# A change to a kernel

A Trainium2 kernel in Tile for eight cores. Each change is traced through the code before it is run; then its result is given, and at the end why.

## The inputs

From the reference program:

~~~python
kernel_name = 'mk_conv_attn_hybrid_d2_conv_nchw256_r2_5ba38e'
~~~

The reference program's inputs, by name, type and shape, before any split over the cores:

~~~text
x: bfloat16 [2, 128, 32, 32]
L0_conv_wq: bfloat16 [128, 128]
L0_conv_bq: bfloat16 [128]
L0_conv_wk: bfloat16 [128, 128]
L0_conv_bk: bfloat16 [128]
L0_conv_wv: bfloat16 [128, 128]
L0_conv_bv: bfloat16 [128]
L0_conv_gamma: bfloat16 [128]
L0_conv_beta: bfloat16 [128]
L1_attn_Wqkv: bfloat16 [128, 3072]
L1_attn_bqkv: bfloat16 [3072]
L1_attn_W0: bfloat16 [1024, 128]
L1_attn_b0: bfloat16 [128]
L1_ffn_Wr: bfloat16 [128, 8]
L1_ffn_br: bfloat16 [8]
L1_ffn_W1: bfloat16 [8, 128, 256]
L1_ffn_b1: bfloat16 [8, 256]
L1_ffn_W2: bfloat16 [8, 256, 128]
L1_ffn_b2: bfloat16 [8, 128]
L1_ffn_gamma: bfloat16 [128]
L1_ffn_beta: bfloat16 [128]
~~~

## The kernel

This version passes the check below. Parts that the changes do not touch are left out, as marked.

~~~python
from contextlib import ExitStack
import numpy as np
import ml_dtypes
import concourse.bass as bass
from concourse import mybir
F32 = mybir.dt.float32
BF = mybir.dt.bfloat16
F16 = mybir.dt.float16
AX = mybir.AxisListType
ALU = mybir.AluOpType
ACT = mybir.ActivationFunctionType
GROUPS = [list(range(8))]
SCALE = 128 ** -0.5
# ... lines 14 to 27 left out
    return mask.astype(ml_dtypes.bfloat16)
def spans(base, third):
    r0 = -(-(base - third) // 3)
    r1 = (base + 1023 - third) // 3
    return r0, r1 - r0 + 1, 3 * r0 + third - base
def gather(tc, dst, src):
    with tc.collective(replica_groups=GROUPS, shared_outs=[dst], sems=1) as cc:
        inc = cc.remote_dma_broadcast_einops(dst, src, remote_sem=cc.sems[0], repeat="R p f -> S p R f")
        cc.wait_inc(cc.sems[0], inc, acquire=[dst])
def kernel(tc, ins, outs):
    nc = tc.nc
    ET = mybir.EngineType
    pid = nc.partition_id()
    qb = pid % 4
    img = pid // 4
    t_mask = nc.inline_tensor(conv_mask(), name="t_mask")
    tab_np = np.concatenate(
        [
            np.eye(128, dtype=np.float32),
            np.kron(np.eye(32), np.full((4, 4), 0.25)).astype(np.float32),
            np.eye(128).astype(ml_dtypes.bfloat16).view(np.float32),
            np.eye(128, dtype=np.float16).view(np.float32),
        ],
        axis=1,
    )
    t_tab = nc.inline_tensor(tab_np, name="t_tab")
    cls = np.zeros((3, 384), np.float16)
    cls[(1 + np.arange(384)) % 3, np.arange(384)] = 1
    t_cls = nc.inline_tensor(cls, name="t_cls")
    two = np.kron(np.eye(2), np.ones((1, 256))).astype(ml_dtypes.bfloat16)
    t_two = nc.inline_tensor(two, name="t_two")
# ... lines 59 to 68 stand in the diff
            return pss.tile([128, 2048], dt, name=name, tag="s")
        def small(name, dt=F32):
            return psm.tile([128, 512 if dt is F32 else 1024], dt, name=name, tag="m")
        xt = cst.tile([128, 1024], BF, name="xt")
        xv = ins["x"][0].rearrange("c h w -> c (h w)")
        nc.sync.dma_start(out=xt[:, 0:512], in_=xv[:, 0:512])
        nc.scalar.dma_start(out=xt[:, 512:1024], in_=xv[:, 512:1024])
        wq = cst.tile([128, 128], BF, name="wq")
        wk = cst.tile([128, 128], BF, name="wk")
# ... lines 78 to 96 stand in the diff
        wqkv = cst.tile([128, 3, 128, 8], BF, name="wqkv")
        nc.sync.dma_start(out=wqkv[:].rearrange("c t d h -> c (t d h)"), in_=ins["L1_attn_Wqkv"][:, :])
        bqkv = cst.tile([128, 3, 8], BF, name="bqkv")
        nc.sync.dma_start(out=bqkv[:], in_=ins["L1_attn_bqkv"][:].rearrange("(t d h) -> d t h", t=3, h=8))
        w0 = cst.tile([128, 8, 128], BF, name="w0")
        nc.sync.dma_start(out=w0[:], in_=ins["L1_attn_W0"][:, :].rearrange("(d h) o -> d h o", h=8))
        b0b = cst.tile([128, 128], BF, name="b0b")
        nc.sync.dma_start(out=b0b[:], in_=ins["L1_attn_b0"][:].partition_broadcast(128))
        clsm = cst.tile([3, 384], F16, name="clsm")
        nc.sync.dma_start(out=clsm[:], in_=t_cls[:, :])
        w1 = cst.tile([128, 8, 256], BF, name="w1")
        nc.sync.dma_start(out=w1[:], in_=ins["L1_ffn_W1"][:, :, :].rearrange("e d f -> d e f"))
        w2 = cst.tile([128, 8, 2, 128], BF, name="w2")
# ... lines 110 to 117 stand in the diff
        nc.sync.dma_start(out=b2[:], in_=ins["L1_ffn_b2"][:, :])
        wr = cst.tile([128, 8], BF, name="wr")
        nc.sync.dma_start(out=wr[:], in_=ins["L1_ffn_Wr"][:, :])
        brb = cst.tile([128, 8], BF, name="brb")
        nc.sync.dma_start(out=brb[:], in_=ins["L1_ffn_br"][:].partition_broadcast(128))
# ... lines 123 to 132 stand in the diff
        nc.gpsimd.tensor_copy(xqb[:], xt[:, bass.ds(qb * 256, 256)])
        ltm = cst.tile([128, 3, 2048], F16, name="ltm")
        ones16 = cst.tile([128, 1], F16, name="ones16")
        nc.vector.memset(ones16[:], 1.0)
        nc.gpsimd.memset(ltm[:].rearrange("c t m -> c (t m)").bitcast(F32), 0.0)
        wh = cst.tile([128, 3, 128], BF, name="wh")
        nc.gpsimd.tensor_copy(wh[:].unsqueeze(3), wqkv[:, :, :, bass.ds(pid, 1)])
        bh = cst.tile([128, 3], BF, name="bh")
        nc.gpsimd.tensor_copy(bh[:].unsqueeze(2), bqkv[:, :, bass.ds(pid, 1)])
        w0h = cst.tile([128, 128], BF, name="w0h")
# ... lines 143 to 150 stand in the diff
        wv16 = cst.tile([128, 3, 128], F16, name="wv16")
        bw16 = cst.tile([3, 128], F16, name="bw16")
# ... lines 153 to 167 stand in the diff
        mv = cst.tile([128, 2], F32, name="mv")
        nc.vector.bn_aggr(mv[:], st[:].rearrange("p a b -> p (a b)"))
        nc.vector.scalar_tensor_tensor(mv[:, 1:2], mv[:, 0:1], mv[:, 0:1], mv[:, 1:2], ALU.mult, ALU.add)
        gs_ps = small("gs_ps")
        nc.tensor.matmul(gs_ps[:, 0:2], lhsT=grp_t, rhs=mv[:], start=True, stop=True)
        gs = cst.tile([128, 2], F32, name="gs")
        nc.vector.tensor_copy(gs[:], gs_ps[:, 0:2])
        gv = cst.tile([128, 4], F32, name="gv")
        nc.vector.scalar_tensor_tensor(gv[:, 0:1], gs[:, 0:1], gs[:, 0:1], gs[:, 1:2], ALU.mult, ALU.subtract)
        rs = cst.tile([128, 1], F32, name="rs")
        nc.scalar.activation(gv[:, 1:2], gv[:, 0:1], ACT.Ln, bias=eps5[:], scale=-1.0)
        nc.scalar.activation(rs[:], gv[:, 1:2], ACT.Exp, scale=-0.5)
        def masked(t, hf):
            sl = slice(hf * 512, hf * 512 + 512)
            nc.tensor.matmul(s_t[t][:, sl], lhsT=idbf, rhs=mask[:, t, sl], start=True, stop=False)
# ... lines 183 to 228 stand in the diff
            nc.scalar.activation(p16[:, t, :], s_t[t][:], ACT.Exp, bias=sm[:, t, 0:1], accum_out=sm[:, t, 1:2])
        def pdiag(t):
# ... lines 231 to 247 stand in the diff
                    o_ps[t],
                    lhsT=v16[:, kt, :],
                    rhs=pt16[:, t, kt * 128 : kt * 128 + 128],
# ... lines 251 to 280 stand in the diff
        nc.scalar.activation(bq[:, 0:1], bmv[:, 1:2], ACT.Ln, bias=eps5[:])
        nc.scalar.activation(bq[:, 1:2], bq[:, 0:1], ACT.Exp, scale=-0.5)
        nc.vector.tensor_scalar(bq[:, 2:3], bmv[:, 0:1], fc32[:, 0:1], -1.0, ALU.mult, ALU.mult)
# ... lines 284 to 295 stand in the diff
        ls = cst.tile([128, 2, 6], F32, name="ls")
        lmv = cst.tile([128, 2, 2], F32, name="lmv")
        for t in range(2):
            nc.tensor.matmul(xT_ps[t], lhsT=x1[:, t, :], rhs=id32, start=False, stop=True)
        for t in range(2):
            nc.vector.bn_stats(ls[:, t, :], xT_ps[t])
        for t in range(2):
            nc.vector.bn_aggr(lmv[:, t, :], ls[:, t, :])
        lr = cst.tile([128, 2, 2], F32, name="lr")
# ... lines 305 to 357 stand in the diff
        q16 = cst.tile([128, 2, 1024], F16, name="q16")
        k16 = cst.tile([128, 2, 1024], F16, name="k16")
        u16 = cst.tile([128, 4, 4, 128], BF, name="u16")
        md = cst.tile([128, 8, 128], F16, name="md")
        nm = cst.tile([128, 16], F32, name="nm")
        den = cst.tile([128, 16], F32, name="den")
        at = cst.tile([128, 16, 3], F32, name="at")
        dj = cst.tile([128, 128], F16, name="dj")
        pe16 = [cst.tile([128, 1024], F16, name=f"pe16_{i}") for i in range(4)]
        def q_evac(b, t, ps):
            r0, n, n0 = spans(1024 * b, t)
            nc.scalar.activation(q16[:, b, n0 : n0 + 3 * n - 2 : 3], ps[:, 0:n], ACT.Identity, bias=bh32[:, t : t + 1])
        def k_evac(b, t, ps):
# ... lines 371 to 376 stand in the diff
            nc.tensor.matmul(ps[:, 0:n], lhsT=wh[:, t, :], rhs=ltf[:, r0 : r0 + n], start=True, stop=True)
        for t in range(3):
            m0 = (t - 1) % 3
            n = len(range(m0, 2048, 3))
            r0 = 1365 + (1 + m0) // 3
            nc.gpsimd.tensor_copy(ltm[:, t, m0 : m0 + 3 * n - 2 : 3], ltf[:, r0 : r0 + n])
        tiles = [(half, b, b * 8 + 2 * i + half) for half in range(2) for b in range(2) for i in range(4)]
        sc = [None] * 16
        u_ps = [None] * 4
        def score(k):
            _, b, tl = tiles[k]
            lo = (tl - b * 8) * 128
            sc[k] = big(f"sc{k}")
            for hf in range(2):
                sl = slice(hf * 512, hf * 512 + 512)
                nc.tensor.matmul(sc[k][:, sl], lhsT=k16[:, b, lo : lo + 128], rhs=q16[:, b, sl], start=True, stop=True)
        def value(k):
            g, i = k // 4, k % 4
            tl = tiles[k][2]
            if i == 0:
                u_ps[g] = small(f"u_ps{g}")
            dst = u_ps[g][:, i * 128 : i * 128 + 128]
            for t in range(3):
                nc.tensor.matmul(dst, lhsT=ltm[:, t, tl * 128 : tl * 128 + 128], rhs=wv16[:, t, :], start=t == 0, stop=t == 2)
        def vmax2(k):
            nc.vector.tensor_reduce(nm[:, k : k + 1], sc[k][:], axis=AX.X, op=ALU.max, negate=True)
        def exp2(k):
            nc.scalar.activation(pe16[k % 4][:], sc[k][:], ACT.Exp, bias=nm[:, k : k + 1], accum_out=den[:, k : k + 1])
        def own(k):
            _, b, tl = tiles[k]
            lo = (tl - b * 8) * 128
            return pe16[k % 4][:, lo : lo + 128]
        e_ps = [None] * 4
        def pick(k):
            g, i = k // 4, k % 4
            nc.gpsimd.tensor_tensor(md[:, k % 8, :], own(k), id16, ALU.mult)
        def picked(g):
            e_ps[g] = small(f"e_ps{g}")
# ... lines 415 to 425 stand in the diff
            nc.vector.tensor_tensor(at[:, g0 : g0 + 4, 1], e_ps[g][:, 0:4], at[:, g0 : g0 + 4, 0], ALU.mult)
            nc.gpsimd.tensor_tensor(
                send[half][:, b * 4 : b * 4 + 4, :],
                u16[:, g, :, :],
                at[:, g0 : g0 + 4, 1:2].to_broadcast([128, 4, 128]),
                ALU.mult,
            )
        def weigh_last(k):
            nc.vector.reciprocal(at[:, k, 0:1], den[:, k : k + 1])
            nc.vector.scalar_tensor_tensor(dj[:], own(k), 1.0, id16, ALU.mult, ALU.mult, accum_out=at[:, k, 1:2])
        def deliver(k):
            nc.vector.tensor_scalar(
                send[1][:, k - 8, :], u16[:, 3, k - 12, :], at[:, k, 0:1], at[:, k, 1:2], ALU.mult, ALU.mult
            )
        def exchange(half):
            with tc.collective(replica_groups=GROUPS, shared_outs=[recv[half][:]], sems=1) as cc:
                inc = cc.remote_dma_broadcast_einops(
                    recv[half][:], send[half][:], remote_sem=cc.sems[0], rearrange="R p S f -> S p R f"
                )
                cc.wait_inc(cc.sems[0], inc, acquire=[recv[half][:]])
        kk = [big(f"kk{i}") for i in range(3)]
        kp = [kk[i // 2][:, i % 2 * 512 : i % 2 * 512 + 512] for i in range(6)]
        def kproj(i):
            proj(2048 + 1024 * (i // 3), i % 3, kp[i])
        qp = []
        def qproj(i):
            qp.append(small(f"qp{i}"))
            proj(1024 * (i // 3), i % 3, qp[i])
        for i in (0, 1):
            kproj(i)
        qproj(0)
        kproj(2)
# ... lines 458 to 464 stand in the diff
            if i + 2 < 6:
                qproj(i + 2)
            if i == 2:
# ... lines 468 to 481 stand in the diff
            if k in (5, 9, 13):
                picked(k // 4 - 1)
            for j in after.get(k, ()):
# ... lines 485 to 496 stand in the diff
            deliver(k)
        weigh_last(15)
# ... lines 499 to 584 stand in the diff
        for e in range(6):
            expert(e)
            if e == 0:
                nc.vector.tensor_reduce(lg[:], pls[:].rearrange("p (i r) e -> p i e r", i=2), axis=AX.X, op=ALU.add)
                nc.vector.tensor_reduce(rt[:, 0:2], lg[:], axis=AX.X, op=ALU.max)
                nc.vector.tensor_tensor(lg[:], lg[:], rt[:, 0:2].unsqueeze(2).to_broadcast([128, 2, 8]), ALU.subtract)
                nc.scalar.activation(th[:, 0, :], lg[:].rearrange("p a b -> p (a b)"), ACT.Tanh, scale=0.5)
        nc.vector.tensor_scalar(th[:, 1, :], th[:, 0, :], -1.0, 1.0, ALU.mult, ALU.add)
        nc.vector.reciprocal(th[:, 2, :], th[:, 1, :])
        ex = cst.tile([128, 2, 8], F32, name="ex")
# ... lines 595 to 629 stand in the diff
            src = w2[:, e, :, :].rearrange("p a b -> p (a b)")
            dst = w2s[:, e, :, :].rearrange("p a b -> p (a b)")
            if e == 2:
                nc.scalar.mul(dst, src, rw[:, 3, e : e + 1])
            elif e == 7:
                nc.gpsimd.tensor_scalar(dst, src, rw[:, 3, e : e + 1], None, ALU.mult)
            else:
                nc.vector.tensor_scalar(dst, src, rw[:, 3, e : e + 1], None, ALU.mult)
        nc.scalar.preload_act_table_set("natural_log_exp_and_others")
        b2j = cst.tile([8, 8], F32, name="b2j")
        b2c = cst.tile([8, 1], F32, name="b2c")
        b2s = cst.tile([8, 128], BF, name="b2s")
        nc.vector.scalar_tensor_tensor(b2j[:], rw[0:8, 3, :], 1.0, tab[0:8, 0:8], ALU.mult, ALU.mult, accum_out=b2c[:])
        nc.vector.tensor_scalar(b2s[:], b2[:], b2c[:], None, ALU.mult)
        lso = cst.tile([128, 2, 6], F32, name="lso")
        lmo = cst.tile([128, 2, 2], F32, name="lmo")
# ... lines 646 to 677 stand in the diff
            )
~~~

## The check

Each version is built for the chip and then run in the instruction-level simulator with its race detector on. The run must end, and the outputs must be finite and agree with the reference within bounds. A version can fail by a data race, a semaphore race, a deadlock, NaN or inf, wrong values, a read of memory that it has not written, or a refusal by the build. The simulator fills memory that was never written with NaN and refuses most reads of bytes that still belong to an earlier tile. Tile gives a tile its slot at its first write; tiles of one tag take their slots in the order in which the code first writes them, while other ready work may be reordered; a deadlock over slots is found when the kernel is built.

## Change 1, to the kernel above

~~~diff
--- before.py
+++ after.py
@@ -59,10 +59,11 @@
     with (
         tc.sbuf_pool(name="cst", bufs=1) as cst,
         tc.manual_schedule(engines={ET.PE, ET.DVE, ET.Activation, ET.Pool}),
+        ExitStack() as rest,
         ExitStack() as banks,
     ):
+        psm = rest.enter_context(tc.psum_pool(name="psm", bufs=2))
         pss = banks.enter_context(tc.psum_pool(name="pss", bufs=3))
-        psm = banks.enter_context(tc.psum_pool(name="psm", bufs=2))
         def big(name):
             return pss.tile([128, 1024], F32, name=name, tag="s")
         def bigh(name, dt):
@@ -78,19 +79,19 @@
         wv = cst.tile([128, 128], BF, name="wv")
         nc.scalar.dma_start(out=wq[:], in_=ins["L0_conv_wq"][:, :])
         nc.scalar.dma_start(out=wk[:], in_=ins["L0_conv_wk"][:, :])
-        nc.scalar.preload_act_table_set("natural_log_exp_and_others")
         tab = cst.tile([128, 384], F32, name="tab")
         nc.sync.dma_start(out=tab[:], in_=t_tab[:, :])
         id32 = tab[:, 0:128]
         grp_t = tab[:, 128:256]
         idbf = tab[:, 256:320].bitcast(BF)
         id16 = tab[:, 320:384].bitcast(F16)
+        nc.scalar.dma_start(out=wv[:], in_=ins["L0_conv_wv"][:, :])
+        nc.scalar.preload_act_table_set("natural_log_exp_and_others")
         mask = cst.tile([128, 2, 1024], BF, name="mask")
         nc.sync.dma_start(
             out=mask[:].rearrange("p t k -> p (t k)"),
             in_=t_mask[bass.ds(qb, 1), :, :].rearrange("o p f -> (o p) f"),
         )
-        nc.sync.dma_start(out=wv[:], in_=ins["L0_conv_wv"][:, :])
         colv = cst.tile([128, 3], BF, name="colv")
         for i, nme in enumerate(("L0_conv_bq", "L0_conv_gamma", "L0_conv_beta")):
             nc.gpsimd.dma_start(out=colv[:, i : i + 1], in_=ins[nme][:].rearrange("(c o) -> c o", o=1))
@@ -110,8 +111,6 @@
         nc.sync.dma_start(out=w2[:], in_=ins["L1_ffn_W2"][:, :, :].rearrange("e (k f) d -> f e k d", k=2))
         b1r = cst.tile([2, 8, 128], BF, name="b1r")
         nc.sync.dma_start(out=b1r[:], in_=ins["L1_ffn_b1"][:, :].rearrange("e (k f) -> k e f", k=2))
-        b1cb = cst.tile([128, 3, 2], BF, name="b1cb")
-        nc.sync.dma_start(out=b1cb[:], in_=ins["L1_ffn_b1"][5:8, :].rearrange("e (k f) -> f e k", k=2))
         twot = cst.tile([2, 512], BF, name="twot")
         nc.sync.dma_start(out=twot[:], in_=t_two[:, :])
         b2 = cst.tile([8, 128], BF, name="b2")
@@ -123,10 +122,14 @@
         fcol = cst.tile([128, 2], BF, name="fcol")
         nc.sync.dma_start(out=fcol[:, 0:1], in_=ins["L1_ffn_gamma"][:].rearrange("(c o) -> c o", o=1))
         nc.sync.dma_start(out=fcol[:, 1:2], in_=ins["L1_ffn_beta"][:].rearrange("(c o) -> c o", o=1))
+        zw = cst.tile([128, 512], BF, name="zw")
+        nc.vector.memset(zw[:], 0.0)
         eps5 = cst.tile([128, 1], F32, name="eps5")
         nc.vector.memset(eps5[:], 1e-5)
         ones32 = cst.tile([128, 1], F32, name="ones32")
         nc.vector.memset(ones32[:], 1.0)
+        one8 = cst.tile([128, 8], F32, name="one8")
+        nc.vector.memset(one8[:], 1.0)
         ones8 = cst.tile([8, 128], BF, name="ones8")
         nc.vector.memset(ones8[:], 1.0)
         xqb = cst.tile([128, 256], BF, name="xqb")
@@ -143,8 +146,8 @@
         nc.gpsimd.tensor_copy(w0h[:].unsqueeze(1), w0[:, bass.ds(pid, 1), :])
         bh32 = cst.tile([128, 3], F32, name="bh32")
         nc.gpsimd.tensor_copy(bh32[:], bh[:])
-        b1c = cst.tile([128, 3, 2], F32, name="b1c")
-        nc.gpsimd.tensor_copy(b1c[:], b1cb[:])
+        bhs = cst.tile([128, 3], F32, name="bhs")
+        nc.gpsimd.tensor_scalar(bhs[:], bh[:], SCALE, None, ALU.mult)
         x1b = cst.tile([128, 2, 128], F32, name="x1b")
         mine = cst.tile([128, 256], F16, name="mine")
         lt = cst.tile([128, 8, 256], F16, name="lt")
@@ -153,15 +156,13 @@
         s_t = [big("s0"), big("s1")]
         def warm(n, dst):
             for _ in range(n):
-                nc.tensor.matmul(dst, lhsT=xt[:, 0:128], rhs=xt[:, 0:512], start=True, stop=True)
+                nc.tensor.matmul(dst, lhsT=zw[:, 0:128], rhs=zw[:], start=True, stop=True)
         def fill(n, dst):
             for _ in range(n):
-                nc.tensor.matmul(dst, lhsT=idbf, rhs=idbf, start=True, stop=True)
-        warm(3, s_t[1][:, 0:512])
+                nc.tensor.matmul(dst, lhsT=zw[:, 0:128], rhs=zw[:, 0:128], start=True, stop=True)
+        warm(8, s_t[1][:, 0:512])
         gt_ps = small("gt_ps")
         nc.tensor.matmul(gt_ps[:, 0:128], lhsT=wq[:], rhs=wk[:], start=True, stop=True)
-        gt32 = cst.tile([128, 128], F32, name="gt32")
-        nc.scalar.copy(gt32[:], gt_ps[:, 0:128])
         st = cst.tile([128, 2, 6], F32, name="st")
         nc.vector.bn_stats(st[:, 0, :], xt[:, 0:512])
         nc.vector.bn_stats(st[:, 1, :], xt[:, 512:1024])
@@ -183,46 +184,53 @@
         bg_ps = small("bg_ps")
         nc.tensor.matmul(bg_ps[:, 0:1], lhsT=wk[:], rhs=colv[:, 0:1], start=True, stop=True)
         bg = cst.tile([128, 2], F32, name="bg")
+        xqn = cst.tile([128, 256], F32, name="xqn")
+        nc.vector.tensor_scalar(xqn[:], xqb[:], gs[:, 0:1], None, ALU.subtract)
         nc.vector.tensor_copy(bg[:, 0:1], bg_ps[:, 0:1])
+        gt32 = cst.tile([128, 128], F32, name="gt32")
+        nc.scalar.mul(gt32[:], gt_ps[:, 0:128], rs[:])
+        nc.vector.tensor_tensor(bg[:, 1:2], bg[:, 0:1], rs[:], ALU.mult)
         warm(2, s_t[1][:, 0:512])
         masked(0, 0)
+        g_ps = [small(f"g_ps{t}")[:, 0:128] for t in range(2)]
+        for t in range(2):
+            nc.tensor.matmul(g_ps[t], lhsT=gt32[:], rhs=xqn[:, t * 128 : t * 128 + 128], start=True, stop=True)
         masked(0, 1)
-        xqn = cst.tile([128, 256], F32, name="xqn")
-        nc.vector.tensor_scalar(xqn[:], xqb[:], gs[:, 0:1], rs[:], ALU.subtract, ALU.mult)
-        g_ps = small("g_ps")
-        nc.tensor.matmul(g_ps[:, 0:256], lhsT=gt32[:], rhs=xqn[:], start=True, stop=True)
-        nc.vector.tensor_tensor(bg[:, 1:2], bg[:, 0:1], rs[:], ALU.mult)
         masked(1, 0)
         masked(1, 1)
-        g_hi = cst.tile([128, 256], F16, name="g_hi")
-        g_lo = cst.tile([128, 256], F16, name="g_lo")
-        gd = cst.tile([128, 256], F32, name="gd")
-        nc.vector.tensor_scalar(g_hi[:], g_ps[:, 0:256], bg[:, 0:1], rs[:], ALU.add, ALU.mult)
-        nc.vector.tensor_scalar(gd[:], g_hi[:], bg[:, 1:2], None, ALU.subtract)
-        nc.vector.scalar_tensor_tensor(g_lo[:], g_ps[:, 0:256], rs[:], gd[:], ALU.mult, ALU.subtract)
-        for g in (g_hi, g_lo):
-            for t in range(2):
-                for hf in range(2):
-                    sl = slice(hf * 512, hf * 512 + 512)
-                    nc.tensor.matmul(
-                        s_t[t][:, sl], lhsT=g[:, t * 128 : t * 128 + 128], rhs=xt[:, sl], start=False, stop=g is g_lo
-                    )
-        wvt_ps = small("wvt_ps", BF)
+        g_hi = cst.tile([128, 2, 128], F16, name="g_hi")
+        g_lo = cst.tile([128, 2, 128], F16, name="g_lo")
+        gd = cst.tile([128, 2, 128], F32, name="gd")
+        nc.vector.tensor_scalar(g_hi[:, 0, :], g_ps[0], bg[:, 0:1], rs[:], ALU.add, ALU.mult)
+        nc.scalar.activation(g_hi[:, 1, :], g_ps[1], ACT.Identity, bias=bg[:, 1:2], scale=rs[:])
+        for t in range(2):
+            nc.vector.tensor_scalar(gd[:, t, :], g_hi[:, t, :], bg[:, 1:2], None, ALU.subtract)
+            nc.vector.scalar_tensor_tensor(g_lo[:, t, :], g_ps[t], rs[:], gd[:, t, :], ALU.mult, ALU.subtract)
+        wvt_ps = bigh("wvt_ps", BF)
         nc.tensor.transpose(wvt_ps[:, 0:128], wv[:], idbf)
         wvr = cst.tile([128, 128], F16, name="wvr")
         nc.scalar.mul(wvr[:], wvt_ps[:, 0:128], rs[:])
+        v16 = cst.tile([128, 8, 128], F16, name="v16")
         v_ps = big("v_ps")
+        def logits(g, t):
+            for hf in range(2):
+                sl = slice(hf * 512, hf * 512 + 512)
+                nc.tensor.matmul(s_t[t][:, sl], lhsT=g[:, t, :], rhs=xt[:, sl], start=False, stop=g is g_lo)
+        logits(g_hi, 0)
+        logits(g_hi, 1)
+        logits(g_lo, 0)
         for kt in range(8):
             nc.tensor.matmul(
                 v_ps[:, kt * 128 : kt * 128 + 128], lhsT=xt[:, kt * 128 : kt * 128 + 128], rhs=wvr[:], start=True, stop=True
             )
-        v16 = cst.tile([128, 8, 128], F16, name="v16")
+        logits(g_lo, 1)
+        nc.scalar.copy(v16[:].rearrange("p a b -> p (a b)"), v_ps[:])
         p16 = cst.tile([128, 2, 1024], F16, name="p16")
         pt16 = cst.tile([128, 2, 1024], F16, name="pt16")
         sm = cst.tile([128, 2, 4], F32, name="sm")
         dg = cst.tile([128, 2, 128], F16, name="dg")
         o_ps = [small(f"o_ps{t}")[:, 0:128] for t in range(2)]
-        pt_ps = [[None, None], [None, None]]
+        pt_ps = [None, None]
         def vmax(t):
             nc.vector.tensor_reduce(sm[:, t, 0:1], s_t[t][:], axis=AX.X, op=ALU.max, negate=True)
         def pexp(t):
@@ -231,17 +239,18 @@
             nc.vector.reciprocal(sm[:, t, 2:3], sm[:, t, 1:2])
             nc.vector.tensor_scalar(dg[:, t, :], id16, sm[:, t, 2:3], None, ALU.mult)
         def ptr(t):
-            for h in range(2):
-                pt_ps[t][h] = big(f"pt_ps{t}{h}")
-                for i in range(4):
-                    kt = h * 4 + i
-                    nc.tensor.matmul(
-                        pt_ps[t][h][:, i * 128 : i * 128 + 128],
-                        lhsT=p16[:, t, kt * 128 : kt * 128 + 128],
-                        rhs=dg[:, t, :],
-                        start=True,
-                        stop=True,
-                    )
+            pt_ps[t] = big(f"pt_ps{t}")
+            for kt in range(8):
+                nc.tensor.matmul(
+                    pt_ps[t][:, kt * 128 : kt * 128 + 128],
+                    lhsT=p16[:, t, kt * 128 : kt * 128 + 128],
+                    rhs=dg[:, t, :],
+                    start=True,
+                    stop=True,
+                )
+        def pt_evac(t):
+            nc.vector.tensor_copy(pt16[:, t, 0:512], pt_ps[t][:, 0:512])
+            nc.scalar.copy(pt16[:, t, 512:1024], pt_ps[t][:, 512:1024])
         def pv(t):
             for kt in range(8):
                 nc.tensor.matmul(
@@ -251,30 +260,63 @@
                     start=kt == 0,
                     stop=kt == 7,
                 )
-        v16f = v16[:].rearrange("p a b -> p (a b)")
         vmax(0)
         vmax(1)
+        whT_ps = bigh("whT_ps", BF)
+        for t in range(3):
+            nc.tensor.transpose(whT_ps[:, t * 128 : t * 128 + 128], wh[:, t, :], idbf)
+        whT = cst.tile([128, 3, 128], BF, name="whT")
+        nc.scalar.copy(whT[:].rearrange("p a b -> p (a b)"), whT_ps[:, 0:384])
         pexp(0)
         pexp(1)
+        wv_ps = big("wv_ps")
+        for t in range(3):
+            nc.tensor.matmul(wv_ps[:, t * 128 : t * 128 + 128], lhsT=whT[:, t, :], rhs=w0h[:], start=True, stop=True)
+        nc.tensor.matmul(wv_ps[0:3, 384:512], lhsT=bh[:], rhs=w0h[:], start=True, stop=True)
         pdiag(0)
-        nc.vector.tensor_copy(v16f[:, 0:512], v_ps[:, 0:512])
-        nc.scalar.copy(v16f[:, 512:1024], v_ps[:, 512:1024])
         ptr(0)
         pdiag(1)
-        nc.vector.tensor_copy(pt16[:, 0, 0:512], pt_ps[0][0][:, 0:512])
-        nc.scalar.copy(pt16[:, 0, 512:1024], pt_ps[0][1][:, 0:512])
+        pt_evac(0)
         ptr(1)
-        nc.vector.tensor_copy(pt16[:, 1, 0:512], pt_ps[1][0][:, 0:512])
-        nc.scalar.copy(pt16[:, 1, 512:1024], pt_ps[1][1][:, 0:512])
+        pt_evac(1)
         pv(0)
         st6 = cst.tile([128, 2, 6], F32, name="st6")
         nc.vector.bn_stats(st6[:, 0, :], o_ps[0])
         pv(1)
         nc.vector.bn_stats(st6[:, 1, :], o_ps[1])
+        nc.scalar.copy(bw16[:], wv_ps[0:3, 384:512])
+        nc.scalar.copy(wv16[:].rearrange("p a b -> p (a b)"), wv_ps[:, 0:384])
         st96 = cst.tile([128, 8, 12], F32, name="st96")
         gather(tc, st96[:], st6[:].rearrange("p a b -> p (a b)"))
+        ones128 = cst.tile([128, 128], F32, name="ones128")
+        nc.vector.memset(ones128[:], 1.0 / 128)
+        wr32 = cst.tile([128, 8], F32, name="wr32")
+        nc.vector.tensor_copy(wr32[:], wr[:])
+        gb32 = cst.tile([128, 2], F32, name="gb32")
+        nc.vector.tensor_copy(gb32[:], fcol[:])
+        br4 = cst.tile([128, 8], F32, name="br4")
+        nc.vector.tensor_scalar(br4[:], brb[:], 0.25, None, ALU.mult)
         fc32 = cst.tile([128, 4], F32, name="fc32")
         nc.vector.tensor_copy(fc32[:, 0:2], colv[:, 1:3])
+        x1 = cst.tile([128, 2, 128], F32, name="x1")
+        xT_ps = [big(f"xT_ps{t}")[:, 0:128] for t in range(2)]
+        for t in range(2):
+            nc.tensor.matmul(xT_ps[t], lhsT=xqb[:, t * 128 : t * 128 + 128], rhs=idbf, start=True, stop=False)
+        bias_ps = big("bias_ps")
+        for i in range(3):
+            nc.tensor.matmul(
+                bias_ps[:, -i % 3 * 128 : -i % 3 * 128 + 128], lhsT=clsm[:, i * 128 : i * 128 + 128], rhs=bw16[:], start=True, stop=True
+            )
+        wm_ps = bias_ps
+        nc.tensor.matmul(wm_ps[:, 512:520], lhsT=ones128[:], rhs=wr32[:], start=True, stop=True)
+        bias_t = cst.tile([128, 6, 128], F16, name="bias_t")
+        nc.scalar.copy(bias_t[:, 0:3, :].rearrange("p a b -> p (a b)"), bias_ps[:, 0:384])
+        nc.gpsimd.tensor_copy(bias_t[:, 3:6, :], bias_t[:, 0:3, :])
+        wrm = cst.tile([128, 8], F32, name="wrm")
+        nc.vector.tensor_tensor(wrm[:], wr32[:], wm_ps[:, 512:520], ALU.subtract)
+        nc.vector.tensor_scalar(wrm[:], wrm[:], 1.0 / 1024, None, ALU.mult)
+        idle = big("idle")
+        fill(10, idle[:, 0:128])
         bmv = cst.tile([128, 2], F32, name="bmv")
         nc.vector.bn_aggr(bmv[:], st96[:].rearrange("p a b -> p (a b)"))
         bq = cst.tile([128, 3], F32, name="bq")
@@ -284,12 +326,6 @@
         ab = cst.tile([128, 2], F32, name="ab")
         nc.vector.scalar_tensor_tensor(ab[:, 1:2], bq[:, 2:3], bq[:, 1:2], fc32[:, 1:2], ALU.mult, ALU.add)
         nc.vector.tensor_scalar(ab[:, 0:1], bq[:, 1:2], fc32[:, 0:1], None, ALU.mult)
-        x1 = cst.tile([128, 2, 128], F32, name="x1")
-        xT_ps = [big(f"xT_ps{t}")[:, 0:128] for t in range(2)]
-        for t in range(2):
-            nc.tensor.matmul(xT_ps[t], lhsT=xqb[:, t * 128 : t * 128 + 128], rhs=idbf, start=True, stop=False)
-        idle = big("idle")
-        fill(16, idle[:, 0:128])
         nc.scalar.activation(x1[:, 0, :], o_ps[0], ACT.Relu, bias=ab[:, 1:2], scale=ab[:, 0:1])
         nc.vector.tensor_scalar(x1[:, 1, :], o_ps[1], ab[:, 0:1], ab[:, 1:2], ALU.mult, ALU.add)
         nc.vector.tensor_scalar(x1[:, 1, :], x1[:, 1, :], 0.0, None, ALU.max)
@@ -305,53 +341,21 @@
         nc.scalar.activation(lr[:, 0, :], lmv[:, :, 1], ACT.Ln, bias=eps5[:])
         nc.scalar.activation(lr[:, 1, :], lr[:, 0, :], ACT.Exp, scale=-0.5)
         fill(12, idle[:, 0:128])
-        nb = cst.tile([128, 1], F32, name="nb")
         lt16 = cst.tile([128, 2, 128], F16, name="lt16")
-        nc.vector.tensor_scalar(nb[:], lmv[:, 1, 0:1], lr[:, 1, 1:2], -1.0, ALU.mult, ALU.mult)
-        nc.vector.tensor_scalar(lt16[:, 0, :], xT_ps[0], lmv[:, 0, 0:1], lr[:, 1, 0:1], ALU.subtract, ALU.mult)
-        nc.scalar.activation(lt16[:, 1, :], xT_ps[1], ACT.Identity, bias=nb[:], scale=lr[:, 1, 1:2])
-        ltT_ps = [small(f"ltT_ps{t}", F16)[:, 0:128] for t in range(2)]
-        for t in range(2):
-            nc.tensor.transpose(ltT_ps[t], lt16[:, t, :], id16)
+        dl = cst.tile([128, 2, 128], F16, name="dl")
+        for t in range(2):
+            nc.vector.tensor_scalar(lt16[:, t, :], xT_ps[t], lmv[:, t, 0:1], None, ALU.subtract)
+        for t in range(2):
+            nc.scalar.mul(dl[:, t, :], id16, lr[:, 1, t : t + 1])
+        ltT_ps = [small(f"ltT_ps{t}")[:, 0:128] for t in range(2)]
+        for t in range(2):
+            nc.tensor.matmul(ltT_ps[t], lhsT=lt16[:, t, :], rhs=dl[:, t, :], start=True, stop=True)
         nc.vector.tensor_copy(mine[:, 0:128], ltT_ps[0])
         nc.scalar.copy(mine[:, 128:256], ltT_ps[1])
         gather(tc, lt[:], mine[:])
         for t in range(2):
             nc.vector.tensor_tensor(x1b[:, t, :], xT_ps[t], b0b[:], ALU.add)
-        whT_ps = bigh("whT_ps", BF)
-        for t in range(3):
-            nc.tensor.transpose(whT_ps[:, t * 128 : t * 128 + 128], wh[:, t, :], idbf)
-        whT = cst.tile([128, 3, 128], BF, name="whT")
-        nc.scalar.copy(whT[:].rearrange("p a b -> p (a b)"), whT_ps[:, 0:384])
-        warm(2, idle[:, 0:512])
-        wv_ps = big("wv_ps")
-        for t in range(3):
-            nc.tensor.matmul(wv_ps[:, t * 128 : t * 128 + 128], lhsT=whT[:, t, :], rhs=w0h[:], start=True, stop=True)
-        nc.tensor.matmul(wv_ps[0:3, 384:512], lhsT=bh[:], rhs=w0h[:], start=True, stop=True)
-        nc.scalar.copy(bw16[:], wv_ps[0:3, 384:512])
-        nc.scalar.copy(wv16[:].rearrange("p a b -> p (a b)"), wv_ps[:, 0:384])
-        warm(2, idle[:, 0:512])
-        ones128 = cst.tile([128, 128], F32, name="ones128")
-        nc.vector.memset(ones128[:], 1.0 / 128)
-        wr32 = cst.tile([128, 8], F32, name="wr32")
-        nc.vector.tensor_copy(wr32[:], wr[:])
-        wm_ps = big("wm_ps")
-        nc.tensor.matmul(wm_ps[:, 0:8], lhsT=ones128[:], rhs=wr32[:], start=True, stop=True)
-        wrm = cst.tile([128, 8], F32, name="wrm")
-        nc.vector.tensor_tensor(wrm[:], wr32[:], wm_ps[:, 0:8], ALU.subtract)
-        nc.vector.tensor_scalar(wrm[:], wrm[:], 1.0 / 1024, None, ALU.mult)
-        bias_ps = big("bias_ps")
-        for i in range(3):
-            nc.tensor.matmul(
-                bias_ps[:, -i % 3 * 128 : -i % 3 * 128 + 128], lhsT=clsm[:, i * 128 : i * 128 + 128], rhs=bw16[:], start=True, stop=True
-            )
-        bias_t = cst.tile([128, 6, 128], F16, name="bias_t")
-        nc.scalar.copy(bias_t[:, 0:3, :].rearrange("p a b -> p (a b)"), bias_ps[:, 0:384])
-        nc.gpsimd.tensor_copy(bias_t[:, 3:6, :], bias_t[:, 0:3, :])
-        gb32 = cst.tile([128, 2], F32, name="gb32")
-        nc.vector.tensor_copy(gb32[:], fcol[:])
-        br4 = cst.tile([128, 8], F32, name="br4")
-        nc.vector.tensor_scalar(br4[:], brb[:], 0.25, None, ALU.mult)
+        warm(5, idle[:, 0:512])
         ltf = lt[:].rearrange("c r f -> c (r f)")
         send = [cst.tile([128, 8, 128], BF, name=f"send{i}") for i in range(2)]
         recv = [cst.tile([128, 8, 128], BF, name=f"recv{i}") for i in range(2)]
@@ -371,6 +375,11 @@
             r0, n, n0 = spans(2048 + 1024 * b, t)
             nc.vector.tensor_scalar(
                 k16[:, b, n0 : n0 + 3 * n - 2 : 3], ps[:, 0:n], bh32[:, t : t + 1], SCALE, ALU.add, ALU.mult
+            )
+        def ka_evac(b, t, ps):
+            r0, n, n0 = spans(2048 + 1024 * b, t)
+            nc.scalar.activation(
+                k16[:, b, n0 : n0 + 3 * n - 2 : 3], ps[:, 0:n], ACT.Identity, bias=bhs[:, t : t + 1], scale=SCALE
             )
         def proj(base, t, ps):
             r0, n, n0 = spans(base, t)
@@ -415,11 +424,14 @@
             for i in range(4):
                 nc.tensor.matmul(e_ps[g][:, i : i + 1], lhsT=md[:, (4 * g + i) % 8, :], rhs=ones16[:], start=True, stop=True)
         def u_evac(g):
+            c0 = -tiles[4 * g][2] % 3
+            if g == 3:
+                nc.vector.tensor_tensor(
+                    u16[:, g, :, :], u_ps[g][:].rearrange("p (a b) -> p a b", a=4), bias_t[:, c0 : c0 + 4, :], ALU.add
+                )
+                return
             nc.scalar.copy(u16[:, g, :, :].rearrange("p a b -> p (a b)"), u_ps[g][:])
-            c0 = tiles[4 * g][2]
-            nc.gpsimd.tensor_tensor(
-                u16[:, g, :, :], u16[:, g, :, :], bias_t[:, -c0 % 3 : -c0 % 3 + 4, :], ALU.add
-            )
+            nc.gpsimd.tensor_tensor(u16[:, g, :, :], u16[:, g, :, :], bias_t[:, c0 : c0 + 4, :], ALU.add)
         def weigh(g):
             half, b, g0 = g // 2, g % 2, g * 4
             nc.vector.reciprocal(at[:, g0 : g0 + 4, 0], den[:, g0 : g0 + 4])
@@ -458,7 +470,7 @@
         qproj(1)
         for i in (3, 4, 5):
             kproj(i)
-        for i in range(4):
+        for i in (0, 1, 2, 3, 5):
             k_evac(i // 3, i % 3, kp[i])
         for i in range(6):
             q_evac(i // 3, i % 3, qp[i])
@@ -468,14 +480,11 @@
                 score(0)
             if i == 3:
                 score(1)
-        vmax2(0)
-        for i in (4, 5):
-            k_evac(1, i % 3, kp[i])
+        ka_evac(1, 1, kp[4])
         score(2)
         after = {2: (0, 1), 3: (2, 3), 5: (4, 5), 6: (6, 7), 8: (8, 9), 9: (10, 11), 11: (12, 13), 12: (14, 15)}
         for k in range(16):
-            if k > 0:
-                vmax2(k)
+            vmax2(k)
             exp2(k)
             if k < 12:
                 pick(k)
@@ -485,12 +494,14 @@
                 value(j)
             if k + 3 < 16:
                 score(k + 3)
-            if k in (4, 7, 10, 13):
-                u_evac(k // 3 - 1)
+            if k in (4, 7, 10, 15):
+                u_evac({4: 0, 7: 1, 10: 2, 15: 3}[k])
             if k in (6, 10, 14):
                 weigh(k // 4 - 1)
             if k == 10:
                 exchange(0)
+        t2s = [small(f"t2s{t}") for t in range(2)]
+        t2_ps = [t2s[t][:, 0:128] for t in range(2)]
         for k in range(12, 15):
             weigh_last(k)
         for k in range(12, 15):
@@ -499,86 +510,75 @@
         deliver(15)
         exchange(1)
         banks.close()
-        t2 = cst.tile([128, 2, 128], F32, name="t2")
-        xx = cst.tile([128, 2, 128], F32, name="xx")
+        t2T = cst.tile([128, 256], F32, name="t2T")
+        t2Tb = cst.tile([128, 256], F32, name="t2Tb")
+        yc = cst.tile([128, 2, 128], F16, name="yc")
+        dr = cst.tile([128, 2, 128], F16, name="dr")
+        rb = cst.tile([128, 2, 128], F32, name="rb")
+        pc = cst.tile([128, 2, 8], F32, name="pc")
         ls3 = cst.tile([128, 2, 6], F32, name="ls3")
         lm3 = cst.tile([128, 2, 2], F32, name="lm3")
-        t2b = cst.tile([128, 2, 128], BF, name="t2b")
-        lr3b = cst.tile([128, 2], BF, name="lr3b")
         ln3 = cst.tile([128, 2], F32, name="ln3")
-        lr3 = cst.tile([128, 2], F32, name="lr3")
         xxT = cst.tile([128, 256], F16, name="xxT")
-        t2T = cst.tile([128, 256], F32, name="t2T")
-        cs = cst.tile([128, 128], F32, name="cs")
         dmy = cst.tile([1, 1], F32, name="dmy")
         p3 = banks.enter_context(tc.psum_pool(name="p3", bufs=1, reuse_waits="tile"))
         def bank(name, tag, bufs):
             return p3.tile([128, 512], F32, name=name, tag=tag, bufs=bufs)
         h_ps = [None] * 8
         def bias1(e):
-            h_ps[e] = bank(f"h_ps{e}", "h", 5)
+            h_ps[e] = bank(f"h_ps{e}", "h", 4)
             nc.tensor.matmul(h_ps[e][:], lhsT=b1r[:, e, :], rhs=twot[:], start=True, stop=False)
-        t2_ps = [bank(f"t2_ps{t}", "t", 2)[:, 0:128] for t in range(2)]
+        t2T_ps = bank("t2T_ps", "y", 1)
         xxT_ps = bank("xxT_ps", "x", 1)
         def resid(t):
+            sl = slice(t * 128, t * 128 + 128)
             for r in range(8):
                 nc.tensor.matmul(t2_ps[t], lhsT=idbf, rhs=recv[t][:, r, :], start=False, stop=r == 7)
+            nc.tensor.matmul(t2T_ps[:, sl], lhsT=x1b[:, t, :], rhs=id32, start=True, stop=False)
+            for r in range(8):
+                nc.tensor.matmul(t2T_ps[:, sl], lhsT=recv[t][:, r, :], rhs=idbf, start=False, stop=r == 7)
             nc.vector.bn_stats(ls3[:, t, :], t2_ps[t])
-            nc.scalar.copy(t2[:, t, :], t2_ps[t])
             nc.vector.bn_aggr(lm3[:, t, :], ls3[:, t, :])
-            nc.vector.tensor_copy(t2b[:, t, :], t2_ps[t])
+            nc.scalar.copy(t2T[:, sl], t2T_ps[:, sl])
             nc.scalar.activation(ln3[:, t : t + 1], lm3[:, t, 1:2], ACT.Ln, bias=eps5[:])
-            nc.scalar.activation(lr3b[:, t : t + 1], ln3[:, t : t + 1], ACT.Exp, scale=-0.5)
-            nc.scalar.activation(lr3[:, t : t + 1], ln3[:, t : t + 1], ACT.Exp, scale=-0.5)
-            if t == 0:
-                nc.vector.tensor_scalar(xx[:, 0, :], t2[:, 0, :], lm3[:, 0, 0:1], lr3[:, 0:1], ALU.subtract, ALU.mult)
+            nc.vector.tensor_scalar(yc[:, t, :], t2_ps[t], lm3[:, t, 0:1], None, ALU.subtract)
+            nc.scalar.activation(rb[:, t, :], ln3[:, t : t + 1].to_broadcast([128, 128]), ACT.Exp, scale=-0.5)
+            nc.scalar.mul(dr[:, t, :], id16, rb[:, t, 0:1])
+            nc.tensor.matmul(t2s[0][:, 128 + 8 * t : 136 + 8 * t], lhsT=t2T[:, sl], rhs=wrm[:], start=True, stop=True)
+            nc.vector.tensor_copy(pc[:, t, :], t2s[0][:, 128 + 8 * t : 136 + 8 * t])
         for t in range(2):
             nc.tensor.matmul(t2_ps[t], lhsT=id32, rhs=x1b[:, t, :], start=True, stop=False)
         resid(0)
-        for e in range(1, 5):
+        nc.tensor.matmul(xxT_ps[:, 0:128], lhsT=yc[:, 0, :], rhs=dr[:, 0, :], start=True, stop=True)
+        nc.vector.tensor_copy(xxT[:, 0:128], xxT_ps[:, 0:128])
+        for e in range(2):
             bias1(e)
-        h_ps[0] = bank("h_ps0", "h", 5)
-        warm(6, h_ps[0][:])
         resid(1)
         nc.scalar.activation(dmy[:], ones32[0:1, :], ACT.Gelu)
-        nc.tensor.transpose(xxT_ps[:, 0:128], xx[:, 0, :], id32)
-        fill(6, h_ps[0][:, 0:128])
-        cl_ps = bank("cl_ps", "t", 2)
-        for t in range(2):
-            nc.tensor.matmul(cl_ps[:, 0:1], lhsT=t2b[:, t, :], rhs=lr3b[:, t : t + 1], start=t == 0, stop=t == 1)
-        nc.vector.tensor_copy(cs[:], cl_ps[:, 0:1].to_broadcast([128, 128]))
-        nc.vector.tensor_scalar(xx[:, 1, :], t2[:, 1, :], lm3[:, 1, 0:1], lr3[:, 1:2], ALU.subtract, ALU.mult)
-        fill(4, h_ps[0][:, 0:128])
-        t2T_ps = bank("t2T_ps", "t", 2)
-        for t in range(2):
-            nc.tensor.transpose(t2T_ps[:, t * 128 : t * 128 + 128], t2[:, t, :], id32)
-        nc.tensor.matmul(cl_ps[:, 8:16], lhsT=cs[:], rhs=wrm[:], start=True, stop=True)
-        nc.tensor.transpose(xxT_ps[:, 128:256], xx[:, 1, :], id32)
-        nc.tensor.matmul(h_ps[0][:], lhsT=b1r[:, 0, :], rhs=twot[:], start=True, stop=False)
+        bias1(2)
+        for t in range(2):
+            nc.tensor.matmul(t2s[0][:, 160:168], lhsT=rb[:, t, :], rhs=pc[:, t, :], start=t == 0, stop=t == 1)
         pl = cst.tile([128, 8], F32, name="pl")
-        nc.vector.tensor_tensor(pl[:], cl_ps[:, 8:16], br4[:], ALU.add)
+        nc.vector.tensor_tensor(pl[:], t2s[0][:, 160:168], br4[:], ALU.add)
+        nc.tensor.matmul(xxT_ps[:, 128:256], lhsT=yc[:, 1, :], rhs=dr[:, 1, :], start=True, stop=True)
+        nc.vector.tensor_copy(xxT[:, 128:256], xxT_ps[:, 128:256])
+        bias1(3)
         pls = cst.tile([128, 8, 8], F32, name="pls")
         gather(tc, pls[:], pl[:])
-        nc.vector.tensor_copy(xxT[:], xxT_ps[:, 0:256])
+        nc.gpsimd.tensor_scalar(t2Tb[:], t2T[:], gb32[:, 1:2], None, ALU.add)
         hh = cst.tile([128, 8, 2, 256], BF, name="hh")
         def expert(e):
-            if e >= 5:
-                h_ps[e] = bank(f"h_ps{e}", "h", 5)
+            if e >= 4:
+                bias1(e)
             for k in range(2):
                 nc.tensor.matmul(
                     h_ps[e][:, k * 256 : k * 256 + 256],
                     lhsT=w1[:, e, k * 128 : k * 128 + 128],
                     rhs=xxT[:],
-                    start=e >= 5,
-                    stop=e >= 5 or k == 1,
+                    start=False,
+                    stop=k == 1,
                 )
-            if e < 5:
-                nc.scalar.activation(hh[:, e, :, :].rearrange("p a b -> p (a b)"), h_ps[e][:], ACT.Gelu)
-            else:
-                for k in range(2):
-                    nc.scalar.activation(
-                        hh[:, e, k, :], h_ps[e][:, k * 256 : k * 256 + 256], ACT.Gelu, bias=b1c[:, e - 5, k : k + 1]
-                    )
+            nc.scalar.activation(hh[:, e, :, :].rearrange("p a b -> p (a b)"), h_ps[e][:], ACT.Gelu)
         lg = cst.tile([128, 2, 8], F32, name="lg")
         rt = cst.tile([128, 16], F32, name="rt")
         th = cst.tile([128, 4, 16], F32, name="th")
@@ -595,35 +595,38 @@
         nc.vector.tensor_scalar(ex[:].rearrange("p a b -> p (a b)"), th[:, 2, :], 2.0, -1.0, ALU.mult, ALU.add)
         nc.vector.tensor_reduce(rt[:, 2:4], ex[:], axis=AX.X, op=ALU.add)
         nc.vector.reciprocal(rt[:, 4:6], rt[:, 2:4])
-        nc.vector.tensor_tensor(ex[:], ex[:], rt[:, 4:6].unsqueeze(2).to_broadcast([128, 2, 8]), ALU.mult)
-        ld = cst.tile([128, 3, 8], F32, name="ld")
+        nc.vector.scalar_tensor_tensor(
+            ex[:], ex[:], 1024.0 / 320.0, rt[:, 4:6].unsqueeze(2).to_broadcast([128, 2, 8]), ALU.mult, ALU.mult
+        )
+        ld = cst.tile([128, 2, 8], F32, name="ld")
         nc.vector.tensor_tensor(ld[:, 0, :], ex[:, 0, :], ex[:, 1, :], ALU.add)
         nc.vector.reciprocal(ld[:, 1, :], ld[:, 0, :])
-        nc.vector.tensor_scalar(ld[:, 2, :], ld[:, 1, :], 320.0 / 1024.0, 1.0, ALU.mult, ALU.min)
         vt = cst.tile([128, 16], F32, name="vt")
         vd = cst.tile([128, 16], F32, name="vd")
-        nc.vector.tensor_tensor(vt[:, 0:8].unsqueeze(1), ex[:, bass.ds(img, 1), :], ld[:, 2:3, :], ALU.mult)
+        nc.vector.scalar_tensor_tensor(
+            vt[:, 0:8].unsqueeze(1), ld[:, 1:2, :], 1.0, ex[:, bass.ds(img, 1), :], ALU.min, ALU.mult
+        )
         nc.vector.max(vt[:, 8:16], vt[:, 0:8])
         nc.vector.tensor_scalar(vd[:], vt[:], vt[:, 8:9], None, ALU.subtract)
-        nc.scalar.activation(th[:, 3, :], vd[:], ACT.Tanh, scale=0.5)
+        nc.scalar.activation(th[:, 3, :], vd[:], ACT.Tanh, scale=0.5 * 320.0 / 1024.0)
         expert(6)
         expert(7)
-        y_ps = [bank(f"y_ps{t}", "h", 5)[:, 0:128] for t in range(2)]
-        for t in range(2):
-            nc.tensor.matmul(y_ps[t], lhsT=id32, rhs=xx[:, t, :], start=True, stop=False)
-        fill(6, bank("idle3", "x", 1)[:, 0:128])
+        y_ps = [bank(f"y_ps{t}", "h", 4)[:, 0:128] for t in range(2)]
+        for t in range(2):
+            nc.tensor.matmul(y_ps[t], lhsT=dr[:, t, :], rhs=yc[:, t, :], start=True, stop=False)
+        fill(24, bank("idle3", "x", 1)[:, 0:128])
         e2 = cst.tile([128, 3, 16], F32, name="e2")
         nc.vector.tensor_scalar(e2[:, 0, :], th[:, 3, :], -1.0, 1.0, ALU.mult, ALU.add)
         nc.vector.reciprocal(e2[:, 1, :], e2[:, 0, :])
-        nc.vector.tensor_scalar(e2[:, 2, :], e2[:, 1, :], 2.0, -1.0, ALU.mult, ALU.add)
-        nc.vector.tensor_reduce(rt[:, 7:8], e2[:, 2, 0:8], axis=AX.X, op=ALU.add)
+        nc.vector.scalar_tensor_tensor(
+            e2[:, 2, 0:8], e2[:, 1, 0:8], 2.0, one8[:], ALU.mult, ALU.subtract, accum_out=rt[:, 7:8]
+        )
         nc.vector.reciprocal(rt[:, 8:9], rt[:, 7:8])
         rw = cst.tile([128, 4, 8], F32, name="rw")
         nc.vector.tensor_scalar(rw[:, 0, :], e2[:, 2, 0:8], e2[:, 1, 9:10], rt[:, 8:9], ALU.subtract, ALU.mult)
         nc.vector.tensor_scalar(rw[:, 1, :], vt[:, 0:8], vt[:, 9:10], 0.5, ALU.is_ge, ALU.mult)
         nc.scalar.activation(rw[:, 2, :], rw[:, 0, :], ACT.Tanh)
         wd = rw[:, 3, :]
-        nc.scalar.activation(t2T[:], t2T_ps[:, 0:256], ACT.Identity, bias=gb32[:, 1:2])
         nc.vector.scalar_tensor_tensor(wd, rw[:, 2, :], 1.0, rw[:, 1, :], ALU.add, ALU.mult)
         w2s = cst.tile([128, 8, 2, 128], BF, name="w2s")
         for e in range(8):
@@ -646,32 +649,46 @@
         lno = cst.tile([128, 2], F32, name="lno")
         lro = cst.tile([128, 2], F32, name="lro")
         z = cst.tile([128, 2, 128], F16, name="z")
+        dz = cst.tile([128, 2, 128], F16, name="dz")
         fin = cst.tile([128, 256], BF, name="fin")
-        zT_ps = [None, None]
-        def combine(t):
-            for e in range(8):
+        def part(t, es):
+            for e in es:
                 for k in range(2):
                     nc.tensor.matmul(
                         y_ps[t], lhsT=hh[:, e, k, t * 128 : t * 128 + 128], rhs=w2s[:, e, k, :], start=False, stop=False
                     )
+        def close(t):
             nc.tensor.matmul(y_ps[t], lhsT=ones8[:], rhs=b2s[:], start=False, stop=True)
             nc.vector.bn_stats(lso[:, t, :], y_ps[t])
             nc.vector.bn_aggr(lmo[:, t, :], lso[:, t, :])
             nc.scalar.activation(lno[:, t : t + 1], lmo[:, t, 1:2], ACT.Ln, bias=eps5[:])
+            nc.vector.tensor_scalar(z[:, t, :], y_ps[t], lmo[:, t, 0:1], None, ALU.subtract)
             nc.scalar.activation(lro[:, t : t + 1], lno[:, t : t + 1], ACT.Exp, scale=-0.5)
+            nc.scalar.mul(dz[:, t, :], id16, lro[:, t : t + 1])
         def finish(t):
             sl = slice(t * 128, t * 128 + 128)
-            zT_ps[t] = p3.tile([128, 1024], F16, name=f"zT_ps{t}", tag="t", bufs=2)
-            nc.vector.tensor_scalar(z[:, t, :], y_ps[t], lmo[:, t, 0:1], lro[:, t : t + 1], ALU.subtract, ALU.mult)
-            nc.tensor.transpose(zT_ps[t][:, 0:128], z[:, t, :], id16)
-            nc.vector.scalar_tensor_tensor(fin[:, sl], zT_ps[t][:, 0:128], gb32[:, 0:1], t2T[:, sl], ALU.mult, ALU.add)
-        combine(0)
-        combine(1)
+            zT = small(f"zT{t}")[:, 0:128]
+            nc.tensor.matmul(zT, lhsT=z[:, t, :], rhs=dz[:, t, :], start=True, stop=True)
+            nc.vector.scalar_tensor_tensor(fin[:, sl], zT, gb32[:, 0:1], t2Tb[:, sl], ALU.mult, ALU.add)
+        part(0, range(8))
+        close(0)
+        part(1, range(8))
+        finish(0)
+        close(1)
+        finish(1)
         fall = cst.tile([128, 8, 256], BF, name="fall")
-        for t in range(2):
-            finish(t)
-            sl = slice(t * 128, t * 128 + 128)
-            gather(tc, fall[:, :, sl], fin[:, sl])
+        with tc.collective(replica_groups=GROUPS, shared_outs=[fall[:]], sems=2) as cc:
+            incs = [
+                cc.remote_dma_broadcast_einops(
+                    fall[:, :, t * 128 : t * 128 + 128],
+                    fin[:, t * 128 : t * 128 + 128],
+                    remote_sem=cc.sems[t],
+                    repeat="R p f -> S p R f",
+                )
+                for t in range(2)
+            ]
+            for t in range(2):
+                cc.wait_inc(cc.sems[t], incs[t], acquire=[fall[:]])
         for b in range(2):
             nc.sync.dma_start(
                 out=outs[0][b].rearrange("c h w -> c (h w)").rearrange("c (r f) -> c r f", r=4), in_=fall[:, 4 * b : 4 * b + 4, :]
~~~

### Trace

1. Hunks in order.
   - Pools: `psm` moves to a new stack `rest`; `pss` stays on `banks`.
   - Loads: `wv` goes to the ACT queue; `b1cb`/`b1c` go; `zw`, `one8` and `bhs` arrive.
   - Front: `rs` moves from `xqn` into `gt32`; `g_ps` splits into two "m" tiles; `wvt_ps` moves to tag "s"; `v_ps` and the logits are reordered; `pt_ps` is one tile per t.
   - Middle: the `whT`, `wv_ps`, `bias_ps` and `wm_ps` blocks move earlier; `ltT_ps` becomes a diagonal matmul.
   - Attention: `ka_evac`; `u_evac(3)` on DVE at k=15.
   - Tail: `t2s` in `psm`; p3 tags h/y/x; a new router product; scaled softmax; `y_ps` from `dr`,`yc`; `zT` in `psm`; one final collective with two semaphores.

2. PSUM space. A `pss` slot is 4 KiB, two banks, so 3 slots make 6 banks; `psm` adds 2, total 8. After `banks.close()` p3 needs h 4 + y 1 + x 1 = 6, with `psm` still holding 2. Exactly 8 banks. `banks` exits before `rest`, so p3 closes before `psm`. This fits.

3. Tag "m", early part: does a third tile wait on itself? The order is gt, gs, bg, g0, g1, o0, o1. `bg_ps` follows the `gs` copy, which frees gs. Should it wait for gt instead, that reader is `nc.scalar.mul(gt32[:], gt_ps[:, 0:128], rs[:])`, which needs only `rs`, hence gs. No cycle. g0 and g1 follow the `gt32` read and the `bg` copy. o0 and o1 follow the `g_lo` reads.

4. Front arithmetic. `g_ps` = gt32ᵀ·xqn sums over the partition, and `rs` multiplies that same partition in either operand, so the product is unchanged. On t=1, `g_ps*rs + bg[:,1]` with bg1 = bg0·rs equals (g+bg0)·rs. `gd` and `g_lo` keep their formula. `bg[:, 1:2]` is written before the ACT read. Each `scalar_tensor_tensor` has one PSUM input.

5. Tag "s", up to the score tiles: s1, s0, wvt, v, whT, wv, pt0, pt1, xT0, xT1, bias, idle, kk0 to kk2.
   - `v_ps` takes the slot freed by `wvr`; `whT_ps` the one freed by the `v16` copy.
   - `wv_ps` follows the `whT` copy. pt0 and pt1 use s0 and s1 after both `pexp`. wv lives to the `wv16` copy.
   - xT0 and xT1 follow `pt_evac`; `bias_ps` follows `wv16`.
   - `idle` needs bias released: its readers, the `bias_t` copy and `nc.vector.tensor_tensor(wrm[:], wr32[:], wm_ps[:, 512:520]...)`, wait only on PE work ahead of `fill(10, ...)`. xT stays live to `x1b`, which precedes kk.
   No cycle appears.

6. Does `wm_ps[:, 512:520]` share a bank with the bias columns? Column 512 of F32 is byte 2048, the second bank, so its clear leaves 0:384 alone. The `bw16` copy precedes the bias matmuls and `ones128`/`wr32` precede the `wm` matmul.

7. Open groups in `s_t`. Each half is its own bank, started by `masked`. `warm(2, s_t[1][:, 0:512])` comes before `masked(1, 0)`. `v_ps` matmuls between `logits(g_lo, 0)` and `logits(g_lo, 1)` are in a different tile. `first_mm` clears only the bank it writes, as the Trainium skill's PSUM page states, so no partial sum is lost.

8. `ltT_ps`: out[channel, token] = Σ lt16[token', channel]·dl[token', token], with `dl` diagonal in rstd. This equals the former transpose of the normalized value, with F16 roundings of rstd and of the product added, small against BF16 data elsewhere. The output is F32, legal for a matmul.

9. Attention evacuations. `ka_evac(1, 1, kp[4])`: i=4 gives b=1, t=1, correct; it computes ps·SCALE + bh·SCALE, and `bhs` is written from `bh` beforehand. kp 5 is evacuated by DVE earlier, so `kk2` frees before `score(2)`. The first use of b=1 is score(4), issued at k=1, after it. `vmax2(0)` moves into the loop ahead of `exp2(0)`.

10. Tag "m" inside the loop.
   - k=2: u0, freed at k=4.
   - k=5: e0, then u1; e0 frees at k=6 (`weigh(0)`), u1 at k=7.
   - k=8: u2. k=9: e1. Both free at k=10.
   - k=11: u3. k=13: e2, freed at 14. u3 is freed at 15.
   `t2s` is first written after that. Never more than two live. Is u16 group 3 ready for `deliver`? `u_evac(3)` is a DVE op at k=15, and `deliver` follows. `c0` is (−tl) mod 3 as before, and c0+4 ≤ 6.

11. `t2s[0]` holds the residual group in columns 0:128 and router columns 128:168. Can `start=True` on 128:136 destroy an open group? resid(0)'s group stopped at r=7 earlier, and the clear removes bits, not data. In resid(1) columns 136:144 go to bank t2s0, while the open group is in t2s1. The DVE reads of `t2_ps[0]` are ordered with PE by same-bank tracking within the tensor. The pair at 160:168 has no matmul in that bank between its halves. Closed.

12. `t2T_ps`: columns 0:128 finish before 128:256 start, so only the ACT read shares the bank, and it is tracked. Its sum is x1bᵀ + Σ recvᵀ, the old transpose.

13. Router: pc[token, e] = t2·wrm, then Σ rstd[token]·pc over both tiles, broadcast by the 128 equal columns of `rb`. The old form summed t2·rstd over tokens and then multiplied by wrm; reassociation makes them equal, now in F32.

14. Scaled softmax. ex is 3.2 times before, so 1/(ex0+ex1) = 0.3125/s, the old value; `vt` is 3.2 times, and Tanh's scale carries 320/1024 to cancel it. `is_ge` compares two scaled values. `e2`: does accum_out with subtract give a sum? The passing `weigh_last` picks a diagonal with op1=mult, where a product would be 0, so the accumulation there is a sum separate from op1. The Trainium skill does not say it for subtract; a small doubt remains.

15. Experts: `bias1(e)` for e≥4 writes tag h (4 slots). e=4 takes h0 after Gelu(0), up to e=7; y0 and y1 follow Gelu(4) and Gelu(5). Every expert matmul now has `start=False` after its bias, including 5 to 7, so no reader of `b1c` remains. `y_ps` starts with drᵀ·yc, rstd times yc, matching `xx`.

16. Tail: zT0 and zT1 take the t2s slots, whose last reads are `yc` and `pl`. `t2Tb` is SBUF to SBUF on gpsimd, written after both `t2T` halves and before `fin`. `dz`, `z` and `b2s` precede their readers.

17. Final collective: two broadcasts write disjoint halves of `fall`, each on its own semaphore, so no wait can be met by the other's increments. `acquire=[fall[:]]` on wait 0 names bytes still in flight from the second, yet the output DMAs follow both waits. How the builder treats that wider acquire is not printed.

18. Weighing: no space excess, slot cycle, lost accumulation or unwritten read was found, and the arithmetic matches. The riskiest new access is the shared bank of `t2s[0]`, closed by resid(0)'s `stop=r == 7` ahead of the router matmul. The `fall` acquire and the subtract accumulation leave modest doubt. The forecast is a pass.

Verdict before the run: it passes the check (chance of passing: 79 in 100).

### Result

The version passed the check.

## Why change 1 passed

A near version deadlocked:

~~~text
concourse.bass_interp.DeadlockException: Deadlock detected!
Tile idle_365 (needed by I-366, InstMatmult from kernel.py::164) is waiting for a slot of tag 's' of pool 'pss' (bufs=3); all of that tag's slots are held by bias_ps_357, xT_ps0_353, xT_ps1_354.
If the tiles on a line above must be live at the same time, raise bufs= for their tag or give some of them another tag.
Core 0, ins I-367, InstMatmult from kernel.py::164 deadlocked waiting for instruction I-366, InstMatmult from kernel.py::164 to start in instruction I-367
Core 0, ins I-368, InstMatmult from kernel.py::164 deadlocked waiting for instruction I-367, InstMatmult from kernel.py::164 to start in instruction I-368
[cut]
~~~

From that version to this one (the hunks that bear on the fault; 6 others are left out):

~~~diff
--- before.py
+++ after.py
@@ -315,4 +313,7 @@
         nc.scalar.copy(bias_t[:, 0:3, :].rearrange("p a b -> p (a b)"), bias_ps[:, 0:384])
         nc.gpsimd.tensor_copy(bias_t[:, 3:6, :], bias_t[:, 0:3, :])
+        wrm = cst.tile([128, 8], F32, name="wrm")
+        nc.vector.tensor_tensor(wrm[:], wr32[:], wm_ps[:, 512:520], ALU.subtract)
+        nc.vector.tensor_scalar(wrm[:], wrm[:], 1.0 / 1024, None, ALU.mult)
         idle = big("idle")
         fill(10, idle[:, 0:128])
@@ -355,7 +356,4 @@
         for t in range(2):
             nc.vector.tensor_tensor(x1b[:, t, :], xT_ps[t], b0b[:], ALU.add)
-        wrm = cst.tile([128, 8], F32, name="wrm")
-        nc.vector.tensor_tensor(wrm[:], wr32[:], wm_ps[:, 512:520], ALU.subtract)
-        nc.vector.tensor_scalar(wrm[:], wrm[:], 1.0 / 1024, None, ALU.mult)
         warm(5, idle[:, 0:512])
         ltf = lt[:].rearrange("c r f -> c (r f)")
~~~

The place nearest to breaking is the third `pss` slot at `idle = big("idle")`. `xT_ps0` and `xT_ps1` are open groups that stay live until the `x1b` additions, so `idle` can only take the slot of `bias_ps`, which is also `wm_ps`. Its readers are the ACT copy into `bias_t` and the DVE subtract into `wrm`. Here both are written before `fill(10, idle[:, 0:128])`, and need only PE work issued ahead of it. The line that keeps it right is `nc.vector.tensor_tensor(wrm[:], wr32[:], wm_ps[:, 512:520], ALU.subtract)` in its place before `idle`.

In the near version that subtract stood after the `x1b` additions. On the scheduled DVE queue it came behind reads of `xT_ps`, which need the closing matmuls `rhs=id32, start=False, stop=True`. Those are behind the fill on PE, and the fill waited for `bias_ps`. The message names exactly these holders: `bias_ps_357`, `xT_ps0_353`, `xT_ps1_354`. The middle of the cycle is read from the code, since the message is cut.

The deciding rule comes from the code and the message: a slot's last reader must not sit behind work that waits for that slot. The near version yielded no program.

On a chip. No chip run of this version is shown, and a pass in the simulator leaves that open.

The trace in hindsight. The forecast was right. Step 5 decided it: it found that `idle` needs `bias_ps` and that its readers "wait only on PE work ahead of `fill(10, ...)`".

Step 11 is false in "while the open group is in t2s1": in `resid(1)` the `t2_ps[1]` group has already stopped at `r == 7` before the router matmul. It is open during `resid(0)`'s router matmul, in the other bank, so the finding stands.

Step 14's doubt about accumulation with subtract and step 17's about the wider acquire are settled for this check by the pass. For step 17, `wait_inc` delays later accesses to `fall`; it does not hold the second send. The other counts hold.

To carry over. When matmuls are packed into one PSUM tile or moved ahead of a filler tile of the same tag, find every reader of the slot to be reused and check that none stands on its engine behind work that needs PE instructions issued after the filler.
